# Expert block rows regrouped in DRAM scratch so each partition's rows of a group are contiguous, with scatter and gather indices remapped to match

A Trainium2 kernel in raw Bass, reviewed for correctness before it was run.

## The reference

~~~python
import numpy as np
import jax
import jax.numpy as jnp
def _softmax(x, axis=-1):
    return jax.nn.softmax(x, axis=axis)
def _gelu(x):
    return jax.nn.gelu(x, approximate=True)
def _silu(x):
    return jax.nn.silu(x)
def _sigmoid(x):
    return jax.nn.sigmoid(x)
def _layernorm(x, axis=-1, eps=1e-05):
    m = jnp.mean(x, axis=axis, keepdims=True)
    v = jnp.var(x, axis=axis, keepdims=True)
    return (x - m) / jnp.sqrt(v + eps)
def _scatter_add(tgt, idx, src, axis=0):
    return tgt.at[idx].add(src)
def _segment_sum(src, seg, n):
    return jax.ops.segment_sum(src, seg, n)
kernel_name = 'mk_macaron_d1_jaxref_r8_0ead74'
def setup_inputs(seed: int=0):
    np.random.seed(seed)
    _w = jnp.asarray
    def _L0_attn_setup():
        import jax, jax.numpy as jnp
        import numpy as np
        D_MODEL = 128
        EXPAND = 2
        D_STATE = 128
        D_CONV = 4
        HEADDIM = 64
        CHUNK = 64
        D_INNER = EXPAND * D_MODEL
        NHEADS = D_INNER // HEADDIM
        CONV_DIM = D_INNER + 2 * D_STATE
        D_IN_PROJ = 2 * D_INNER + 2 * D_STATE + NHEADS
        EPS = 1e-05
        def _segsum(a):
            T = a.shape[-1]
            cs = jnp.cumsum(a, -1)
            ss = cs[..., :, None] - cs[..., None, :]
            mask = jnp.tril(jnp.ones((T, T), dtype=bool))
            return jnp.where(mask, ss, -jnp.inf)
        def _ssd(xdt, A, Bm, Cm):
            b, l, h, p = xdt.shape
            c = l // CHUNK
            xr = xdt.reshape(b, c, CHUNK, h, p)
            Ar = A.reshape(b, c, CHUNK, h).transpose(0, 3, 1, 2)
            Br = Bm.reshape(b, c, CHUNK, -1)
            Cr = Cm.reshape(b, c, CHUNK, -1)
            Acs = jnp.cumsum(Ar, -1)
            Lmat = jnp.exp(_segsum(Ar))
            Y_diag = jnp.einsum('bcln,bcsn,bhcls,bcshp->bclhp', Cr, Br, Lmat, xr)
            decay_states = jnp.exp(Acs[..., -1:] - Acs)
            states = jnp.einsum('bcln,bhcl,bclhp->bchpn', Br, decay_states, xr)
            A_last = jnp.pad(Acs[..., -1], ((0, 0), (0, 0), (1, 0)))
            decay_chunk = jnp.exp(_segsum(A_last))
            states = jnp.concatenate([jnp.zeros_like(states[:, :1]), states], axis=1)
            new_states = jnp.einsum('bhzc,bchpn->bzhpn', decay_chunk, states)
            prev = new_states[:, :-1]
            Y_off = jnp.einsum('bcln,bchpn,bhcl->bclhp', Cr, prev, jnp.exp(Acs))
            return (Y_diag + Y_off).reshape(b, l, h, p)
        key = jax.random.key(seed)
        ks = jax.random.split(key, 8)
        B, L = (4, 256)
        x = jax.random.normal(ks[0], (B, L, D_MODEL), dtype=jnp.float32)
        W_in = jax.random.normal(ks[1], (D_IN_PROJ, D_MODEL), dtype=jnp.float32) * 0.02
        conv_w = jax.random.normal(ks[2], (CONV_DIM, D_CONV), dtype=jnp.float32) * 0.2
        conv_b = jax.random.normal(ks[3], (CONV_DIM,), dtype=jnp.float32) * 0.02
        dt = jax.random.uniform(ks[4], (NHEADS,), minval=0.001, maxval=0.1)
        dt_bias = (dt + jnp.log(-jnp.expm1(-dt))).astype(jnp.float32)
        A_log = jnp.log(jax.random.uniform(ks[5], (NHEADS,), minval=1.0, maxval=16.0)).astype(jnp.float32)
        Dskip = jnp.ones((NHEADS,), dtype=jnp.float32)
        norm_w = jnp.ones((D_INNER,), dtype=jnp.float32)
        W_out = jax.random.normal(ks[6], (D_MODEL, D_INNER), dtype=jnp.float32) * 0.02
        ln_g = jnp.ones((D_MODEL,), dtype=jnp.float32)
        ln_b = jnp.zeros((D_MODEL,), dtype=jnp.float32)
        return {'x': x, 'W_in': W_in, 'conv_w': conv_w, 'conv_b': conv_b, 'dt_bias': dt_bias, 'A_log': A_log, 'Dskip': Dskip, 'norm_w': norm_w, 'W_out': W_out, 'ln_g': ln_g, 'ln_b': ln_b}
    _L0_attn_in = _L0_attn_setup()
    def _L0_ffn_setup():
        import jax, jax.numpy as jnp
        import numpy as np
        HIDDEN = 128
        NUM_EXPERTS = 8
        TOP_K = 2
        B, S = (4, 128)
        key = jax.random.key(seed)
        ks = jax.random.split(key, 8)
        H, E = (HIDDEN, NUM_EXPERTS)
        sc = lambda fan_in: 1.0 / np.sqrt(fan_in)
        x = jax.random.normal(ks[0], (B, S, H), dtype=jnp.float32)
        Wr = jax.random.uniform(ks[1], (H, E), minval=-sc(H), maxval=sc(H), dtype=jnp.float32)
        br = jax.random.uniform(ks[2], (E,), minval=-sc(H), maxval=sc(H), dtype=jnp.float32)
        W1 = jax.random.uniform(ks[3], (E, H, 2 * H), minval=-sc(H), maxval=sc(H), dtype=jnp.float32)
        b1 = jax.random.uniform(ks[4], (E, 2 * H), minval=-sc(H), maxval=sc(H), dtype=jnp.float32)
        W2 = jax.random.uniform(ks[5], (E, 2 * H, H), minval=-sc(2 * H), maxval=sc(2 * H), dtype=jnp.float32)
        b2 = jax.random.uniform(ks[6], (E, H), minval=-sc(2 * H), maxval=sc(2 * H), dtype=jnp.float32)
        return {'x': x, 'Wr': Wr, 'br': br, 'W1': W1, 'b1': b1, 'W2': W2, 'b2': b2}
    _L0_ffn_in = _L0_ffn_setup()
    _d = {'L0_attn_x': _L0_attn_in['x'], 'L0_attn_W_in': _L0_attn_in['W_in'], 'L0_attn_conv_w': _L0_attn_in['conv_w'], 'L0_attn_conv_b': _L0_attn_in['conv_b'], 'L0_attn_dt_bias': _L0_attn_in['dt_bias'], 'L0_attn_A_log': _L0_attn_in['A_log'], 'L0_attn_Dskip': _L0_attn_in['Dskip'], 'L0_attn_norm_w': _L0_attn_in['norm_w'], 'L0_attn_W_out': _L0_attn_in['W_out'], 'L0_attn_ln_g': _L0_attn_in['ln_g'], 'L0_attn_ln_b': _L0_attn_in['ln_b'], 'L0_ffn_Wr': _L0_ffn_in['Wr'], 'L0_ffn_br': _L0_ffn_in['br'], 'L0_ffn_W1': _L0_ffn_in['W1'], 'L0_ffn_b1': _L0_ffn_in['b1'], 'L0_ffn_W2': _L0_ffn_in['W2'], 'L0_ffn_b2': _L0_ffn_in['b2']}
    _x0 = _d['L0_attn_x']
    _d['L0_attn_x'] = jax.random.normal(jax.random.fold_in(jax.random.key(seed), 1), (32, 256, 128), dtype=_x0.dtype)
    del _x0
    return _d
def reference(L0_attn_x, L0_attn_W_in, L0_attn_conv_w, L0_attn_conv_b, L0_attn_dt_bias, L0_attn_A_log, L0_attn_Dskip, L0_attn_norm_w, L0_attn_W_out, L0_attn_ln_g, L0_attn_ln_b, L0_ffn_Wr, L0_ffn_br, L0_ffn_W1, L0_ffn_b1, L0_ffn_W2, L0_ffn_b2):
    def _L0_attn_ref(x, W_in, conv_w, conv_b, dt_bias, A_log, Dskip, norm_w, W_out, ln_g, ln_b):
        import jax, jax.numpy as jnp
        import numpy as np
        D_MODEL = 128
        EXPAND = 2
        D_STATE = 128
        D_CONV = 4
        HEADDIM = 64
        CHUNK = 64
        D_INNER = EXPAND * D_MODEL
        NHEADS = D_INNER // HEADDIM
        CONV_DIM = D_INNER + 2 * D_STATE
        D_IN_PROJ = 2 * D_INNER + 2 * D_STATE + NHEADS
        EPS = 1e-05
        def _segsum(a):
            T = a.shape[-1]
            cs = jnp.cumsum(a, -1)
            ss = cs[..., :, None] - cs[..., None, :]
            mask = jnp.tril(jnp.ones((T, T), dtype=bool))
            return jnp.where(mask, ss, -jnp.inf)
        def _ssd(xdt, A, Bm, Cm):
            b, l, h, p = xdt.shape
            c = l // CHUNK
            xr = xdt.reshape(b, c, CHUNK, h, p)
            Ar = A.reshape(b, c, CHUNK, h).transpose(0, 3, 1, 2)
            Br = Bm.reshape(b, c, CHUNK, -1)
            Cr = Cm.reshape(b, c, CHUNK, -1)
            Acs = jnp.cumsum(Ar, -1)
            Lmat = jnp.exp(_segsum(Ar))
            Y_diag = jnp.einsum('bcln,bcsn,bhcls,bcshp->bclhp', Cr, Br, Lmat, xr)
            decay_states = jnp.exp(Acs[..., -1:] - Acs)
            states = jnp.einsum('bcln,bhcl,bclhp->bchpn', Br, decay_states, xr)
            A_last = jnp.pad(Acs[..., -1], ((0, 0), (0, 0), (1, 0)))
            decay_chunk = jnp.exp(_segsum(A_last))
            states = jnp.concatenate([jnp.zeros_like(states[:, :1]), states], axis=1)
            new_states = jnp.einsum('bhzc,bchpn->bzhpn', decay_chunk, states)
            prev = new_states[:, :-1]
            Y_off = jnp.einsum('bcln,bchpn,bhcl->bclhp', Cr, prev, jnp.exp(Acs))
            return (Y_diag + Y_off).reshape(b, l, h, p)
        B, L, _ = x.shape
        mu = jnp.mean(x, -1, keepdims=True)
        var = jnp.mean((x - mu) ** 2, -1, keepdims=True)
        xn = (x - mu) * jax.lax.rsqrt(var + EPS) * ln_g + ln_b
        zxbcdt = xn @ W_in.T
        z = zxbcdt[..., :D_INNER]
        xBC = zxbcdt[..., D_INNER:D_INNER + CONV_DIM]
        dt_raw = zxbcdt[..., D_INNER + CONV_DIM:]
        xp = jnp.pad(xBC, ((0, 0), (D_CONV - 1, 0), (0, 0)))
        conv = conv_b + sum((xp[:, k:k + L, :] * conv_w[:, k] for k in range(D_CONV)))
        xBC = jax.nn.silu(conv)
        xs = xBC[..., :D_INNER]
        Bm = xBC[..., D_INNER:D_INNER + D_STATE]
        Cm = xBC[..., D_INNER + D_STATE:]
        dt = jax.nn.softplus(dt_raw + dt_bias)
        A = -jnp.exp(A_log)
        xh = xs.reshape(B, L, NHEADS, HEADDIM)
        y = _ssd(xh * dt[..., None], dt * A, Bm, Cm)
        y = y + Dskip[None, None, :, None] * xh
        y = y.reshape(B, L, D_INNER)
        y = y * jax.nn.silu(z)
        y = y * jax.lax.rsqrt(jnp.mean(y * y, -1, keepdims=True) + EPS) * norm_w
        y = y @ W_out.T
        return y + x
    def _L0_ffn_ref(x, Wr, br, W1, b1, W2, b2):
        import jax, jax.numpy as jnp
        import numpy as np
        HIDDEN = 128
        NUM_EXPERTS = 8
        TOP_K = 2
        B, S = (4, 128)
        B_, S_, H = x.shape
        xf = x.reshape(-1, H)
        logits = xf @ Wr + br
        topk_w, topk_idx = jax.lax.top_k(logits, TOP_K)
        topk_w = jax.nn.softmax(topk_w, axis=-1)
        gate = jnp.sum(jax.nn.one_hot(topk_idx, NUM_EXPERTS, dtype=xf.dtype) * topk_w[..., None], axis=1)
        h = jax.nn.relu(jnp.einsum('th,ehf->etf', xf, W1) + b1[:, None, :])
        y = jnp.einsum('etf,efh->eth', h, W2) + b2[:, None, :]
        out = jnp.einsum('te,eth->th', gate, y)
        return out.reshape(B_, S_, H)
    x = L0_attn_x
    x = x + 0.5 * _L0_ffn_ref(_layernorm(x, axis=-1), L0_ffn_Wr, L0_ffn_br, L0_ffn_W1, L0_ffn_b1, L0_ffn_W2, L0_ffn_b2)
    x = x + _L0_attn_ref(_layernorm(x, axis=-1), L0_attn_W_in, L0_attn_conv_w, L0_attn_conv_b, L0_attn_dt_bias, L0_attn_A_log, L0_attn_Dskip, L0_attn_norm_w, L0_attn_W_out, L0_attn_ln_g, L0_attn_ln_b)
    x = x + 0.5 * _L0_ffn_ref(_layernorm(x, axis=-1), L0_ffn_Wr, L0_ffn_br, L0_ffn_W1, L0_ffn_b1, L0_ffn_W2, L0_ffn_b2)
    return x
_drawn_inputs = setup_inputs
def setup_inputs(seed=0):
    import zlib
    import numpy as np
    out = dict(_drawn_inputs(seed))
    spreads = {'L0_attn_Dskip': (1.0, 0.2),
     'L0_attn_norm_w': (1.0, 0.577),
     'L0_attn_ln_g': (1.0, 0.2),
     'L0_attn_ln_b': (0.0, 0.386)}
    factors = {'L0_attn_dt_bias': 8.0, 'L0_attn_A_log': 8.0, 'L0_ffn_b1': 5.118, 'L0_ffn_b2': 2.844}
    for name, (base, spread) in spreads.items():
        noise = np.random.default_rng([zlib.crc32(name.encode()), seed]).standard_normal(out[name].shape)
        drawn = base * np.exp(spread * noise) if base else spread * noise
        out[name] = jnp.asarray(drawn.astype(out[name].dtype))
    for name, factor in factors.items():
        out[name] = (out[name] * factor).astype(out[name].dtype)
    return out
~~~

## The kernel before

This version passed the check below.

Parts that the change does not touch are left out, as marked.

~~~python
from contextlib import ExitStack
from itertools import chain
import concourse.bass as bass
from concourse import mybir
ALU = mybir.AluOpType
ACT = mybir.ActivationFunctionType
AX = mybir.AxisListType
F32 = mybir.dt.float32
BF16 = mybir.dt.bfloat16
I32 = mybir.dt.int32
ENGINE = mybir.EngineType
P = 128
D = 128
D_INNER = 256
NHEADS = 4
HEADDIM = D_INNER // NHEADS
NSTATE = 128
D_CONV = 4
NEXP = 8
FF = 256
EPS = 1e-5
SEQ = 256
CH = SEQ // P
BW = 4
TW = BW * CH
ROWS_BOUND = (2 * TW * P + NEXP * (P - 1)) // P
GROUP = 4
IN_FLIGHT = 3
RING = GROUP * IN_FLIGHT
NB = -(-ROWS_BOUND // RING) * RING
GROUPS = NB // GROUP
ROUNDS = NB // RING
ZCOL, XCOL, DTCOL = 0, D_INNER, 2 * D_INNER + 2 * NSTATE
NPROJ = DTCOL + NHEADS
MAGIC = 0x5F3759DF
HUGE = 3.0e38
class Chain:
    def __init__(self, eng, sem, base):
        self.eng, self.sem, self.base, self.k = eng, sem, base, 0
    def mark(self, ins):
        ins.then_inc(self.sem, 1)
        self.k += 1
    def settle(self):
        self.eng.wait_ge(self.sem, self.base + self.k)
    def link(self, ins):
        self.mark(ins)
        yield
        self.settle()
def advance(side, pieces=1):
    for _ in range(pieces):
        next(side, None)
def alternate(a, b):
    live = [a, b]
    while live:
        for chain_ in list(live):
            if next(chain_, live) is live:
                live.remove(chain_)
            else:
                yield
def finish(side):
    for _ in side:
        pass
RSQRT_STEPS = 12
DISPATCH_STEPS = 2 * TW + 1 + RSQRT_STEPS + 30
MIX0_STEPS = 3 * TW + 2 * RSQRT_STEPS + 17
SCAN_STEPS = 2 * BW + 1 + RSQRT_STEPS
COMBINE_STEPS = TW
def build_program(nc, x, w_in_t, conv_w, conv_b, dt_bias, a_log, dskip, norm_w, w_out_t,
                  ln_g, ln_b, wr, br, w1, b1, w2, b2, out):
    n_seq = x.shape[0]
    NT = n_seq * SEQ // P
    NW = NT // TW
    assert NT == NW * TW and NW > 4
    x_rows = x.rearrange("b (c p) d -> p (b c) d", p=P)
    out_rows = out.rearrange("b (c p) d -> p (b c) d", p=P)
    sorted_in = [nc.dram_tensor(f"sorted_in{p}", [NB * P, D], F32, kind="Internal").ap() for p in range(2)]
    sorted_out = [nc.dram_tensor(f"sorted_out{p}", [NB * P, D], F32, kind="Internal").ap() for p in range(2)]
    w1_dram = nc.dram_tensor("w1_dram", [NEXP, P, FF + 2], F32, kind="Internal").ap()
    cs_dram = nc.dram_tensor("cs_rows", [CH * BW * NHEADS, P], F32, kind="Internal").ap()
    with ExitStack() as ctx:
        def sb(name, shape, dt=F32):
            return ctx.enter_context(nc.sbuf_tensor(name, shape, dt))
        def sem(name):
            return ctx.enter_context(nc.semaphore(name))
        ident = sb("ident", [P, P])
        upper = sb("upper", [P, P])
        below_bf = sb("below_bf", [P, P], BF16)
        ones = sb("ones", [P, P])
        ones_bf = sb("ones_bf", [P, P], BF16)
        causal = sb("causal", [P, 3, P])
        expert_rev = sb("expert_rev", [P, TW, NEXP])
        tile_start = sb("tile_start", [P, NEXP, TW])
        block_no = sb("block_no", [1, NB, NEXP])
        not_first = sb("not_first", [P, NEXP, TW])
        itmp = sb("itmp", [P, NB * NEXP], I32)
        w_in_sb = sb("w_in_sb", [P, NPROJ])
        w_out_sb = sb("w_out_sb", [P, 2, D])
        conv_w_sb = sb("conv_w_sb", [P, 4, D_CONV])
        conv_b_sb = sb("conv_b_sb", [P, 4])
        dtb_sb = sb("dtb_sb", [P, NHEADS])
        aneg_sb = sb("aneg_sb", [P, NHEADS])
        dskip_sb = sb("dskip_sb", [P, 2])
        normw_sb = sb("normw_sb", [P, 2])
        lng_sb = sb("lng_sb", [P, 1])
        lnb_sb = sb("lnb_sb", [P, 1])
        wr_pad = sb("wr_pad", [P, 64])
        br_sb = sb("br_sb", [P, NEXP])
        w2_sb = sb("w2_sb", [P, 2 * NEXP, D])
        b2_part = [sb(f"b2_part{i}", [1, NEXP * D], BF16) for i in range(3)]
        b2_parts = sb("b2_parts", [3, NEXP, D], BF16)
        X = sb("X", [P, NT, D])
        stats = sb("stats", [P, TW, 6])
        mv = sb("mv", [P, TW, 2])
        rs_v = sb("rs_v", [P, TW])
        rs_i = sb("rs_i", [P, TW], I32)
        rs_h = sb("rs_h", [P, TW])
        rs_t = sb("rs_t", [P, TW])
        rs_y = sb("rs_y", [P, TW], I32)
        mix_stats = sb("mix_stats", [P, TW, 6])
        mix_mv = sb("mix_mv", [P, TW, 2])
        mix_v = sb("mix_v", [P, TW])
        mix_i = sb("mix_i", [P, TW], I32)
        mix_h = sb("mix_h", [P, TW])
        mix_t = sb("mix_t", [P, TW])
        mix_y = sb("mix_y", [P, TW], I32)
        fin_v = sb("fin_v", [P, TW])
        fin_i = sb("fin_i", [P, TW], I32)
        fin_h = sb("fin_h", [P, TW])
        fin_t = sb("fin_t", [P, TW])
        fin_y = sb("fin_y", [P, TW], I32)
        xn = sb("xn", [P, 2, TW, D])
        xnT = sb("xnT", [P, TW * P])
        lg = sb("lg", [P, TW, NEXP])
        lg2 = sb("lg2", [P, TW, NEXP])
        sc = sb("sc", [P, TW, NEXP])
        oh = sb("oh", [P, 2, TW, NEXP])
        chosen = sb("chosen", [P, TW, NEXP], BF16)
        mx = sb("mx", [P, 4, TW])
        dm = sb("dm", [P, TW])
        ex = sb("ex", [P, TW])
        incl = sb("incl", [P, NEXP, TW])
        rank = sb("rank", [P, NEXP, TW])
        cmp = sb("cmp", [P, NEXP, TW])
        nblk = sb("nblk", [P, NEXP])
        bend = sb("bend", [P, NEXP])
        bstart = sb("bstart", [P, NEXP])
        bcmp = sb("bcmp", [1, NB, NEXP])
        bsum = sb("bsum", [1, NB])
        pos = sb("pos", [P, 2, TW])
        idx = sb("idx", [P, 2, 2, TW], I32)
        gate = sb("gate", [P, 2, 2, TW])
        block_expert = sb("block_expert", [1, 2, NB], I32)
        xb = sb("xb", [P, RING, D])
        w1b = sb("w1b", [P, RING, FF + 2])
        xbT = sb("xbT", [P, 2, P])
        hb = sb("hb", [P, 2, 2, P])
        yb = sb("yb", [P, RING, D])
        yg = sb("yg", [P, 2, TW, D])
        un = sb("un", [P, TW, D])
        unT = sb("unT", [P, TW * P])
        r1 = sb("r1", [P, TW])
        dtx = sb("dtx", [P, CH, BW, NHEADS])
        dta = sb("dta", [P, CH, BW, NHEADS])
        dte = sb("dte", [P, CH, BW, NHEADS])
        dtu = sb("dtu", [P, CH, BW, NHEADS])
        dtl = sb("dtl", [P, CH, BW, NHEADS])
        dtr = sb("dtr", [P, CH, BW, NHEADS])
        dt_t = sb("dt_t", [P, CH, BW, NHEADS])
        a_t = sb("a_t", [P, CH, BW, NHEADS])
        cs_t = sb("cs_t", [P, CH * BW * NHEADS])
        ncs_t = sb("ncs_t", [P, CH, BW, NHEADS])
        cs_r = sb("cs_r", [CH * BW * NHEADS, P])
        csb = sb("csb", [P, CH, BW * NHEADS, P])
        acc = sb("acc", [P, 3, 2 * SEQ])
        xbc = sb("xbc", [P, 4, BW * SEQ])
        zs = sb("zs", [P, 2, BW * SEQ])
        xdt = sb("xdt", [P, 2, CH, NHEADS, HEADDIM])
        gm = sb("gm", [P, 2, 3, P])
        decay = sb("decay", [P, 2, 3 * NHEADS * P])
        w1_whole = decay[:].rearrange("p j a -> p (j a)")[:, 0:NEXP * (FF + 2)].rearrange("p (e f) -> p e f", e=NEXP)
        w1_rows, w1_bias = w1_whole[:, :, 0:FF], w1_whole[:, :, FF:FF + 2]
        b2_row, b2_rest = (zs[0:1, i, 0:NEXP * D] for i in range(2))
        yz = sb("yz", [P, 2, 2, SEQ])
        sq = sb("sq", [P, 2, 2, SEQ])
        o_sb = sb("o_sb", [P, BW, 2 * D + 2 * 64])
        bank = [ctx.enter_context(nc.psum_tensor(f"bank{i}", [P, 512], F32)) for i in range(8)]
        def per_slot(name):
            return [sem(f"{name}_slot{p}") for p in range(2)]
        def per_group(name):
            return [[sem(f"{name}_slot{p}_group{s}") for s in range(IN_FLIGHT)] for p in range(2)]
        router_loaded = sem("router_loaded")
        weights_loaded = sem("weights_loaded")
        pool_consts = sem("pool_consts")
        pool_fill = sem("pool_fill")
# ... lines 195 to 212 left out
        d_rank = per_slot("d_rank")
        d_plan = per_slot("d_plan")
        scattered = per_slot("scattered")
        w1_loaded = per_group("w1_loaded")
# ... lines 217 to 264 left out
        WEIGHT_DMAS = 15
        POOL_CONSTS = 10
# ... lines 267 to 276 left out
        def expert_of(eng, p, b):
            return nc.values_load(block_expert[0:1, p, b:b + 1], engines=[eng], min_val=0, max_val=NEXP - 1,
                                  skip_runtime_bounds_check_because="the routing's minimum keeps it in 0 to NEXP - 1")
        T_BANKS, H_BANKS, Y_BANKS = ((0,), (0, 1)), (2, 3), ((4,), (4, 5))
        PROJECT_BANKS = (1, 5, 7)
        PROJECT_TILES = [("xBC", i, q) for q in range(2) for i in range(4)] + [("z", m, q) for q in range(2) for m in range(2)]
        def decay_view(s):
            first = s[:, 0:NHEADS * SEQ].rearrange("p (h l) -> p h l", h=NHEADS)
            second = s[:, NHEADS * SEQ:].rearrange("p (h l) -> p h l", h=NHEADS)
            return first, second
        LOOP_FROM, LOOP_TO = 2, NW - 2
        def has(v):
            return not isinstance(v, int) or 0 <= v < NW
        def served(v, p):
            if isinstance(v, int):
                return min(v + 1, NW - 1) if p == 0 else max(v - 1, 0)
            return v + 1 if p == 0 else v - 1
        def wait_past(eng, semaphore, value):
            if not isinstance(value, int) or value > 0:
# ... lines 296 to 304 left out
            last_steps()
        block = ctx.enter_context(nc.Block())
        @block.sync
        def _(sp):
            def load_x(v):
                sp.dma_start(X[:, bass.ds(v * TW, TW), :], x_rows[:, bass.ds(v * TW, TW), :]).then_inc(x_loaded, 16)
            load_x(0)
            sp.wait_ge(pool_fill, 1)
            sp.dma_start(wr_pad[:, 0:NEXP], wr).then_inc(router_loaded, 16)
            sp.dma_start(br_sb[:], br.partition_broadcast(P)).then_inc(router_loaded, 16)
            loads = [
                (w1_rows, w1.rearrange("e h f -> h e f")), (w1_bias, b1),
                (b2_row, b2.rearrange("e d -> (e d)").unsqueeze(0)),
                (lng_sb[:], ln_g), (lnb_sb[:], ln_b),
                (dtb_sb[:], dt_bias.partition_broadcast(P)), (aneg_sb[:], a_log.partition_broadcast(P)),
                (conv_w_sb[:], conv_w), (conv_b_sb[:], conv_b), (normw_sb[:], norm_w),
                (w2_sb[:], w2.rearrange("e (m p) n -> p (e m) n", p=P)),
                (w_in_sb[:], w_in_t), (w_out_sb[:], w_out_t.rearrange("(m p) n -> p m n", p=P)),
                *((dskip_sb[64 * g:64 * g + 64, :], dskip[g].partition_broadcast(64)) for g in range(2)),
            ]
            assert len(loads) == WEIGHT_DMAS
            for dst, src in loads:
                sp.dma_start(dst, src).then_inc(weights_loaded, 16)
            sp.wait_ge(pool_fill, 2)
            zero = yg[:].rearrange("p k i d -> p (k i) d")
            for p in (1, 0):
                rows = sorted_in[p].rearrange("(k p) d -> p k d", p=P)
                for a in range(0, NB, 2 * TW):
                    k = min(2 * TW, NB - a)
                    sp.dma_start(rows[:, a:a + k, :], zero[:, 0:k, :]).then_inc(sorted_zeroed[p], 16)
            sp.wait_ge(weights_loaded, 16 * WEIGHT_DMAS)
            sp.dma_start(w1_dram.rearrange("e h f -> h e f"), w1_whole).then_inc(w1_stored, 16)
            load_x(1)
            sp.wait_ge(w1_stored, 16)
            sp.wait_ge(b2_split, 5)
            for i in range(3):
                sp.dma_start(b2_parts[i:i + 1].rearrange("p e d -> p (e d)"), b2_part[i][:]).then_inc(b2_ready, 16)
            def wait_sp(semaphore, value):
                wait_past(sp, semaphore, value)
                step_past(sp, sp_past)
            def experts_of(p, g):
                return [expert_of(ENGINE.SP, p, GROUP * g + a) for a in range(GROUP)]
            def rows_of(dram, g):
                return dram[g * GROUP * P:(g + 1) * GROUP * P, :].rearrange("(a p) d -> p a d", p=P)
            def load(p, g, experts):
                s = g % IN_FLIGHT
                sp.dma_start(xb[:, GROUP * s:GROUP * s + GROUP, :], rows_of(sorted_in[p], g)).then_inc(xb_loaded[p][s], 16)
                for a, e in enumerate(experts):
                    sp.dma_start(w1b[:, GROUP * s + a, :], w1_dram[bass.ds(e, 1)].rearrange("a h f -> (a h) f")).then_inc(w1_loaded[p][s], 16)
            def store(v, p, g):
                s = g % IN_FLIGHT
                wait_sp(e_y[p], v * NB + GROUP * (g + 1))
                sp.dma_start(rows_of(sorted_out[p], g), yb[:, GROUP * s:GROUP * s + GROUP, :]).then_inc(y_stored[p][s], 16)
            def sources_ready(v, p):
                wait_sp(d_plan[p], v + 1)
                wait_sp(scattered[p], 256 * (v + 1))
            def first_loads(v, p):
                sources_ready(v, p)
                for g in range(IN_FLIGHT):
                    load(p, g, experts_of(p, g))
            def store_decays(w):
                wait_sp(cs_loaded, 16 * w)
                wait_sp(m_csr, w + 1)
                sp.dma_start(cs_dram, cs_r[:]).then_inc(cs_stored, 16)
            def spread_decays(w):
                wait_sp(cs_stored, 16 * (w + 1))
                sp.dma_start(csb[:].rearrange("p c k l -> p (c k l)"),
                             cs_dram.rearrange("r l -> (r l)").partition_broadcast(P)).then_inc(cs_loaded, 16)
            def store_out(w, p, combines):
                wait_sp(c_x[p], TW * combines)
                sp.dma_start(out_rows[:, bass.ds(w * TW, TW), :],
                             X[:, bass.ds(w * TW, TW), :]).then_inc(out_stored, 16)
            def experts(v, p, next_v, w=None):
                if w is not None:
                    store_decays(w)
                wait_sp(gathered[p], 256 * v)
                coming = experts_of(p, IN_FLIGHT)
                for g in range(GROUPS):
                    ahead = g + IN_FLIGHT
                    if ahead == GROUPS and next_v is not None:
                        sources_ready(next_v, 1 - p)
                        coming = experts_of(1 - p, 0)
                    store(v, p, g)
                    if g == 1 and w is not None:
                        spread_decays(w)
                    if ahead < GROUPS:
                        load(p, ahead, coming)
                        if ahead + 1 < GROUPS:
                            coming = experts_of(p, ahead + 1)
                    elif next_v is not None:
                        load(1 - p, ahead - GROUPS, coming)
                        if ahead + 1 < GROUPS + IN_FLIGHT:
                            coming = experts_of(1 - p, ahead + 1 - GROUPS)
            def step(k):
                if has(k + 1):
                    if not has(k - 2):
                        first_loads(k, 0)
                        load_x(k + 2)
                    experts(k, 0, None, k)
                else:
                    store_decays(k)
# ... lines 406 to 410 left out
                first_loads(k, 1)
                experts(k, 1, k + 1 if has(k + 2) else None)
            first_loads(0, 1)
            experts(0, 1, None)
            wait_sp(d_plan[0], 1)
            load_x(2)
            first_loads(0, 0)
            experts(0, 0, None)
            store_decays(0)
            spread_decays(0)
# ... lines 421 to 426 left out
            first_loads(NW - 1, 0)
            experts(NW - 1, 0, None)
            store_out(NW - 2, 1, NW)
            store_out(NW - 1, 0, NW)
            sp.wait_ge(out_stored, 16 * NW)
        @block.gpsimd
        def _(pool):
# ... lines 434 to 460 left out
            def scatter(v, p):
                pool.wait_ge(d_plan[p], v + 1)
                pool.wait_ge(sorted_zeroed[p], 16 * -(-NB // (2 * TW)))
                wait_past(pool, e_T[p], v * NB)
                step_past(pool, pool_past)
                for k in range(2):
                    for i in range(TW):
                        pool.indirect_dma_start(
                            out=sorted_in[p], out_offset=bass.IndirectOffsetOnAxis(ap=idx[:, p, k, i:i + 1], axis=0),
                            in_=xn[:, p, i, :], in_offset=None).then_inc(scattered[p], 16)
            def gather(v, p, other):
                for s in range(IN_FLIGHT):
# ... lines 473 to 476 left out
                for k in range(2):
                    for i in range(TW):
                        pool.indirect_dma_start(
                            out=yg[:, k, i, :], out_offset=None, in_=sorted_out[p],
                            in_offset=bass.IndirectOffsetOnAxis(ap=idx[:, p, k, i:i + 1], axis=0)).then_inc(gathered[p], 16)
            def step(k):
                if has(k - 2):
# ... lines 484 to 503 left out
        def _(act):
# ... lines 505 to 627 left out
            ROUTE_AT = (11, 13, 22)
            PROJECT_AT = (1, 3) + tuple(range(5, 23))
            PREPARE_AT = (1, 15, 17, 19, 20, 22)
# ... lines 631 to 639 left out
        def _(pe):
            def small_banks_free(plans0, plans1, prepared):
                wait_past(pe, d_plan[0], plans0)
                wait_past(pe, d_plan[1], plans1)
                wait_past(pe, m_chain, prepared * MIX0_STEPS)
                wait_past(pe, m_csr, prepared)
# ... lines 646 to 695 left out
            def experts(v, p, done, side, at, second=iter(()), second_at=()):
                t_banks, y_banks = T_BANKS[p], Y_BANKS[p]
                pe.wait_ge(d_plan[p], v + 1)
                def turn_x(b):
                    if b % GROUP == 0:
                        pe.wait_ge(xb_loaded[p][b % RING // GROUP], 16 * (ROUNDS * v + b // RING + 1))
                    if b >= len(t_banks):
                        pe.wait_ge(e_xT[p], v * NB + b + 1 - len(t_banks))
                    pe.transpose(bank[t_banks[b % len(t_banks)]][:, 0:P], xb[:, b % RING, :], ident[:]).then_inc(e_T[p], 1)
                def up(b):
                    if b % GROUP == 0:
                        pe.wait_ge(w1_loaded[p][b % RING // GROUP], 16 * GROUP * (ROUNDS * v + b // RING + 1))
                    pe.wait_ge(e_xT[p], v * NB + b + 1)
                    if b >= 2:
# ... lines 710 to 716 left out
                def down(b):
# ... lines 718 to 730 left out
                    mm.then_inc(e_Y[p], 1)
                numbers = [None, None]
                turn_x(0)
                turn_x(1)
# ... lines 735 to 831 left out
            ROUTE_AT = (10, 12, 14, 19)
            PROJECT_AT = (0, 2, 4, 6, 8, 10, 12, 14, 16, 18, 20, 21)
            PREPARE_AT = (15, 16, 18, 21, 22)
# ... lines 835 to 843 left out
        def _(dve):
            def rsqrt(ch, bufs):
                v, i, h, t, yi = (b[:] for b in bufs)
                y = yi.bitcast(F32)
                yield from ch.link(dve.tensor_scalar(i, v.bitcast(I32), 1, None, ALU.logical_shift_right))
                yield from ch.link(dve.tensor_scalar(yi, i, -1.0, float(MAGIC), ALU.mult, ALU.add))
                yield from ch.link(dve.tensor_scalar(h, v, -0.5, None, ALU.mult))
                for _ in range(3):
                    yield from ch.link(dve.tensor_tensor(t, y, y, ALU.mult))
# ... lines 853 to 857 left out
            def x_tile(w, i):
                return X[:, bass.ds(w * TW + i, 1), :].rearrange("p a d -> p (a d)")
            def moments(ch, w, stats, mv, var_eps):
                for i in range(TW):
                    ch.mark(dve.bn_stats(stats[:, i, :], x_tile(w, i)))
                    yield
                ch.settle()
                step_past(dve, dve_past)
                for i in range(TW):
                    ch.mark(dve.bn_aggr(mv[:, i, :], stats[:, i, :]))
                    yield
                ch.settle()
                yield from ch.link(dve.tensor_scalar(var_eps[:], mv[:, :, 1], EPS, None, ALU.add))
            def over_experts(a):
                return a.unsqueeze(2).broadcast_to([P, TW, NEXP])
            def route(v, p, other):
                w = served(v, p)
                if p == 0 or isinstance(v, int) and v == 0:
                    dve.wait_ge(x_loaded, 16 * (w + 1))
                    step_past(dve, dve_past)
                ch = Chain(dve, d_chain[p], v * DISPATCH_STEPS)
                stats_, mv_, bufs = (mix_stats, mix_mv, prep) if p == 0 else (stats, mv, rs)
                yield from moments(ch, w, stats_, mv_, bufs[0])
# ... lines 881 to 887 left out
                dve.wait_ge(d_logits[p], v + 1)
                logits = bank[6][:].rearrange("p (i e) -> p i e", i=TW)[:, :, 0:NEXP]
                yield from ch.link(dve.tensor_tensor(lg[:], logits, br_sb[:].unsqueeze(1).broadcast_to([P, TW, NEXP]),
                                                     ALU.add))
                src = lg
                for k in range(2):
                    yield from ch.link(dve.tensor_reduce(mx[:, 2 * k, :], src[:], AX.X, ALU.max))
                    yield from ch.link(dve.tensor_tensor(sc[:], src[:], over_experts(mx[:, 2 * k, :]), ALU.is_equal))
                    yield from ch.link(dve.tensor_tensor(sc[:], sc[:], expert_rev[:], ALU.mult))
                    yield from ch.link(dve.tensor_reduce(mx[:, 2 * k + 1, :], sc[:], AX.X, ALU.max))
                    yield from ch.link(dve.tensor_tensor(oh[:, k], expert_rev[:], over_experts(mx[:, 2 * k + 1, :]),
                                                         ALU.is_equal))
                    if k == 0:
                        yield from ch.link(dve.scalar_tensor_tensor(lg2[:], oh[:, 0], -HUGE, lg[:], ALU.mult, ALU.add))
                        src = lg2
                dve.tensor_tensor(chosen[:], oh[:, 0], oh[:, 1], ALU.add).then_inc(d_chosen[p], 1)
                dve.tensor_tensor(dm[:], mx[:, 2, :], mx[:, 0, :], ALU.subtract).then_inc(d_margin[p], 1)
                yield
                def places():
                    dve.wait_ge(d_rank[p], v + 1)
                    before = bank[6][:, 0:64].rearrange("p (e i) -> p e i", e=NEXP)
                    total = bank[6][:, 64:128].rearrange("p (e i) -> p e i", e=NEXP)
                    yield from ch.link(dve.tensor_tensor_scan(incl[:].rearrange("p e i -> p (e i)"),
                                                              not_first[:].rearrange("p e i -> p (e i)"),
                                                              bank[6][:, 64:128], 0.0, ALU.mult, ALU.add))
                    yield from ch.link(dve.tensor_tensor(rank[:], incl[:], total, ALU.subtract))
                    yield from ch.link(dve.tensor_tensor(rank[:], rank[:], before, ALU.add))
                    yield from ch.link(dve.tensor_tensor(cmp[:], incl[:, :, TW - 1:TW].broadcast_to([P, NEXP, TW]),
                                                         tile_start[:], ALU.is_gt))
                    yield from ch.link(dve.tensor_reduce(nblk[:], cmp[:], AX.X, ALU.add))
                    yield from ch.link(dve.tensor_tensor_scan(bend[:], ones[:, 0:NEXP], nblk[:], 0.0, ALU.mult, ALU.add))
                    yield from ch.link(dve.tensor_tensor(bstart[:], bend[:], nblk[:], ALU.subtract))
                    yield from ch.link(dve.scalar_tensor_tensor(rank[:], bstart[:].unsqueeze(2).broadcast_to([P, NEXP, TW]),
                                                                float(P), rank[:], ALU.mult, ALU.add))
                    by_tile = rank[:].rearrange("p e i -> p i e")
                    for k in range(2):
                        yield from ch.link(dve.tensor_tensor(sc[:], oh[:, k], by_tile, ALU.mult))
                        yield from ch.link(dve.tensor_reduce(pos[:, k, :], sc[:], AX.X, ALU.add))
                    yield from ch.link(dve.tensor_tensor(bcmp[:], bend[0:1, :].unsqueeze(1).broadcast_to([1, NB, NEXP]),
                                                         block_no[:], ALU.is_le))
                    yield from ch.link(dve.tensor_reduce(bsum[:], bcmp[:], AX.X, ALU.add))
                    wait_past(dve, gathered[p], 256 * v)
                    ch.mark(dve.tensor_scalar(block_expert[0:1, p, :], bsum[:], float(NEXP - 1), None, ALU.min))
                    dve.tensor_copy(idx[:, p], pos[:]).then_inc(d_plan[p], 1)
                    yield
                if p == 0:
                    yield from places()
                    yield from other
                else:
                    yield from alternate(other, places())
                dve.wait_ge(d_exp[p], v + 1)
                yield from ch.link(dve.tensor_scalar(rs_t[:], ex[:], 2.0, 2.0, ALU.mult, ALU.add))
                yield from ch.link(dve.reciprocal(gate[:, p, 0, :], rs_t[:]))
                yield from ch.link(dve.tensor_tensor(gate[:, p, 1, :], gate[:, p, 0, :], ex[:], ALU.mult))
                assert ch.k == DISPATCH_STEPS, ch.k
                dve.wait_ge(d_plan[p], v + 1)
                step_past(dve, dve_past)
            def combine(v, p):
                w = served(v, p)
                ch = Chain(dve, c_chain[p], v * COMBINE_STEPS)
                dve.wait_ge(gathered[p], 256 * (v + 1))
                for i in range(TW):
                    ch.mark(dve.scalar_tensor_tensor(x_tile(w, i), yg[:, 0, i, :], gate[:, p, 0, i:i + 1],
                                                     x_tile(w, i), ALU.mult, ALU.add))
                    yield
                ch.settle()
                for i in range(TW):
                    dve.scalar_tensor_tensor(x_tile(w, i), yg[:, 1, i, :], gate[:, p, 1, i:i + 1],
                                             x_tile(w, i), ALU.mult, ALU.add).then_inc(c_x[p], 1)
                    yield
                dve.wait_ge(c_x[p], TW * (v + 1))
                step_past(dve, dve_past)
                assert ch.k == COMBINE_STEPS
            def prepare(v):
                ch = Chain(dve, m_chain, v * MIX0_STEPS)
                step_past(dve, dve_past)
                yield from moments(ch, v, mix_stats, mix_mv, mix_v)
                yield from rsqrt(ch, prep)
                y = mix_y[:].bitcast(F32)
                yield from ch.link(dve.tensor_copy(r1[:], y))
                yield from ch.link(dve.tensor_tensor(mix_t[:], r1[:], r1[:], ALU.mult))
                yield from ch.link(dve.tensor_tensor(mix_v[:], mix_t[:], mix_mv[:, :, 1], ALU.mult))
                yield from ch.link(dve.tensor_scalar(mix_v[:], mix_v[:], EPS, None, ALU.add))
                yield from rsqrt(ch, prep)
                yield from ch.link(dve.tensor_tensor(mix_h[:], r1[:], y, ALU.mult))
                for i in range(TW):
                    dve.tensor_scalar(un[:, i, :], x_tile(v, i), mix_mv[:, i, 0:1], mix_h[:, i:i + 1],
                                      ALU.subtract, ALU.mult).then_inc(m_u, 1)
                    yield
                yield from ch.link(dve.scalar_tensor_tensor(mix_t[:], mix_mv[:, :, 0], -1.0, r1[:], ALU.mult, ALU.mult))
                yield from ch.link(dve.tensor_scalar(mix_v[:], r1[:], 1.0, None, ALU.add))
                dve.wait_ge(m_u, TW * (v + 1))
                for i in range(TW):
                    ch.mark(dve.tensor_scalar(x_tile(v, i), x_tile(v, i), mix_v[:, i:i + 1], mix_t[:, i:i + 1],
                                              ALU.mult, ALU.add))
                    yield
                dve.wait_ge(m_dt, v + 1)
                raw = bank[7][:].rearrange("p (j c f) -> p c j f", j=BW, c=CH)[:, :, :, 64 - NHEADS:64]
                for c in range(CH):
                    ch.mark(dve.tensor_tensor(dtx[:, c], raw[:, c], dtb_sb[:].unsqueeze(1).broadcast_to([P, BW, NHEADS]),
                                              ALU.add))
                yield
                ch.settle()
                dve.scalar_tensor_tensor(dta[:], dtx[:], -1.0, dtx[:], ALU.mult, ALU.max).then_inc(m_abs, 1)
                yield
                dve.wait_ge(m_exp, v + 1)
                dve.tensor_scalar(dtu[:], dte[:], 1.0, None, ALU.add).then_inc(m_one, 1)
                yield
                dve.wait_ge(m_one, v + 1)
                ch.mark(dve.reciprocal(dtr[:], dtu[:]))
                yield from ch.link(dve.tensor_scalar(dta[:], dtu[:], -1.0, None, ALU.add))
                yield from ch.link(dve.scalar_tensor_tensor(dta[:], dta[:], -1.0, dte[:], ALU.mult, ALU.add))
                yield from ch.link(dve.tensor_tensor(dta[:], dta[:], dtr[:], ALU.mult))
# ... lines 1001 to 1009 left out
                dve.tensor_copy(cs_t[:], sums).then_inc(m_cst, 1)
                yield from ch.link(dve.tensor_scalar(ncs_t[:].rearrange("p c j h -> p (c j h)"), sums, -1.0, None,
                                                     ALU.mult))
                step_past(dve, dve_past)
                assert ch.k == MIX0_STEPS, ch.k
            def prepare_weights():
                dve.wait_ge(weights_loaded, 16 * WEIGHT_DMAS)
                dve.wait_ge(fixed_act, 1)
                dve.tensor_scalar(aneg_sb[:], aneg_sb[:], -1.0, None, ALU.mult).then_inc(fixed_dve, 1)
                for m in range(2):
                    dve.tensor_scalar(w_out_sb[:, m, :], w_out_sb[:, m, :], normw_sb[:, m:m + 1], None,
                                      ALU.mult).then_inc(fixed_dve, 1)
                rest = b2_row
# ... lines 1023 to 1030 left out
            def experts(v, p, done, sides):
                y_banks = Y_BANKS[p]
                def rows(b):
                    dve.wait_ge(e_Y[p], v * NB + b + 1)
                    s = b % RING
                    if b % GROUP == 0 and b >= RING:
                        dve.wait_ge(y_stored[p][s // GROUP], 16 * (ROUNDS * v + b // RING))
                    elif b % GROUP == 0:
                        for q in range(2):
                            wait_past(dve, y_stored[q][s // GROUP], 16 * ROUNDS * done[q])
                    dve.tensor_copy(yb[:, s, :], bank[y_banks[b % len(y_banks)]][:, 0:P]).then_inc(e_y[p], 1)
                for b in range(NB):
# ... lines 1043 to 1065 left out
            def mixer(w, side):
# ... lines 1067 to 1086 left out
                def gated(j):
                    dve.wait_ge(b_Y, BW * w + j + 1)
                    wait_past(dve, b_O, BW * w + j - 1)
                    for m in range(2):
                        t = slice(SEQ * j, SEQ * j + SEQ)
                        ch.mark(dve.scalar_tensor_tensor(yz[:, j % 2, m, :], xbc[:, m, t], dskip_sb[:, m:m + 1],
                                                         bank[2 + j % 2][:, SEQ * m:SEQ * m + SEQ], ALU.mult, ALU.add))
                    advance(side, GATED_SIDE[j][0])
                    ch.settle()
                    dve.tensor_tensor(yz[:, j % 2], yz[:, j % 2], zs[:, :, SEQ * j:SEQ * j + SEQ],
                                      ALU.mult).then_inc(b_yz, 1)
# ... lines 1098 to 1156 left out
            NORM, CHOICE = 2 * TW + 1 + RSQRT_STEPS + TW, 13 + 14
            WEIGHTS_SIDE = ((0, 0), (2, 4), (1, 2), (2, 2))
            GATED_SIDE = ((2, 2), (0, 0), (2, 2), (2, 4))
            assert sum(map(sum, WEIGHTS_SIDE + GATED_SIDE)) == CHOICE
            ROUTE_RATE = [6, 6, 4, 4, 3, 3, 3, 3, 3, 2, 0, 0, 0, 0, 3, 3, 4, 3, 0] + [6] * (NB - 19)
            TAP_RATE = [0, 0] + [2, 1] * 8 + [0] * (NB - 18)
            NORM_RATE = [0] * 10 + [4, 4, 4, 3, 3, 3, 3, 3, 3, 3, 2, 2] + [0] * (NB - 22)
            assert sum(NORM_RATE) == NORM
            PREPARE_RATE = [5] * 4 + [11, 11, 12, 8, 8, 8, 9, 9] + [4] * 6 + [5] * (NB - 18)
# ... lines 1166 to 1182 left out
def kernel(**inputs):
# ... lines 1184 to 1186 left out
    def col(v, m):
        v = np.asarray(v)
        return np.ascontiguousarray(np.moveaxis(v.reshape(m, P, *v.shape[1:]), 0, 1))
    a = {k.removeprefix("L0_"): np.asarray(v) for k, v in inputs.items()}
    arrays = {
# ... lines 1192 to 1201 left out
    args = {n: nc.dram_tensor(f"in_{n}", v.shape, mybir.dt.from_np(v.dtype), kind="ExternalInput").ap()
            for n, v in arrays.items()}
    out = nc.dram_tensor("out", a["attn_x"].shape, F32, kind="ExternalOutput").ap()
    build_program(nc, out=out, **args)
    result = run_bass_kernel_spmd(nc, [{f"in_{n}": v for n, v in arrays.items()}], core_ids=[0])
    return result.results[0]["out"]
~~~

## The change

The sorted token scratch is read and written in groups of four 128-row blocks. The change stores the four rows that one partition needs side by side, so that a group load or store moves one 2 KiB run per partition instead of four 512-byte runs. The routing plan turns each token's sorted position into this layout with integer masks and shifts on VectorE before it publishes `idx`. The step count of the dispatch chain grows by the operations added.

~~~diff
--- before.py
+++ after.py
@@ -60,9 +60,9 @@
 def finish(side):
     for _ in side:
         pass
 RSQRT_STEPS = 12
-DISPATCH_STEPS = 2 * TW + 1 + RSQRT_STEPS + 30
+DISPATCH_STEPS = 2 * TW + 1 + RSQRT_STEPS + 35
 MIX0_STEPS = 3 * TW + 2 * RSQRT_STEPS + 17
 SCAN_STEPS = 2 * BW + 1 + RSQRT_STEPS
 COMBINE_STEPS = TW
 def build_program(nc, x, w_in_t, conv_w, conv_b, dt_bias, a_log, dskip, norm_w, w_out_t,
@@ -147,8 +147,11 @@
         bcmp = sb("bcmp", [1, NB, NEXP])
         bsum = sb("bsum", [1, NB])
         pos = sb("pos", [P, 2, TW])
         idx = sb("idx", [P, 2, 2, TW], I32)
+        slot = sb("slot", [P, 2, TW], I32)
+        in_block = sb("in_block", [P, 2, TW], I32)
+        in_group = sb("in_group", [P, 2, TW], I32)
         gate = sb("gate", [P, 2, 2, TW])
         block_expert = sb("block_expert", [1, 2, NB], I32)
         xb = sb("xb", [P, RING, D])
         w1b = sb("w1b", [P, RING, FF + 2])
@@ -344,9 +347,9 @@
                 step_past(sp, sp_past)
             def experts_of(p, g):
                 return [expert_of(ENGINE.SP, p, GROUP * g + a) for a in range(GROUP)]
             def rows_of(dram, g):
-                return dram[g * GROUP * P:(g + 1) * GROUP * P, :].rearrange("(a p) d -> p a d", p=P)
+                return dram[g * GROUP * P:(g + 1) * GROUP * P, :].rearrange("(p a) d -> p a d", a=GROUP)
             def load(p, g, experts):
                 s = g % IN_FLIGHT
                 sp.dma_start(xb[:, GROUP * s:GROUP * s + GROUP, :], rows_of(sorted_in[p], g)).then_inc(xb_loaded[p][s], 16)
                 for a, e in enumerate(experts):
@@ -927,9 +930,19 @@
                                                          block_no[:], ALU.is_le))
                     yield from ch.link(dve.tensor_reduce(bsum[:], bcmp[:], AX.X, ALU.add))
                     wait_past(dve, gathered[p], 256 * v)
                     ch.mark(dve.tensor_scalar(block_expert[0:1, p, :], bsum[:], float(NEXP - 1), None, ALU.min))
-                    dve.tensor_copy(idx[:, p], pos[:]).then_inc(d_plan[p], 1)
+                    ch.mark(dve.tensor_copy(slot[:], pos[:]))
+                    ch.settle()
+                    ch.mark(dve.tensor_scalar(in_block[:], slot[:], P - 1, GROUP.bit_length() - 1, ALU.bitwise_and,
+                                              ALU.logical_shift_left))
+                    ch.mark(dve.tensor_scalar(in_group[:], slot[:], P.bit_length() - 1, GROUP - 1, ALU.logical_shift_right,
+                                              ALU.bitwise_and))
+                    ch.settle()
+                    ch.mark(dve.tensor_tensor(in_block[:], in_block[:], in_group[:], ALU.bitwise_or))
+                    ch.mark(dve.tensor_scalar(slot[:], slot[:], -GROUP * P, None, ALU.bitwise_and))
+                    ch.settle()
+                    dve.tensor_tensor(idx[:, p], slot[:], in_block[:], ALU.bitwise_or).then_inc(d_plan[p], 1)
                     yield
                 if p == 0:
                     yield from places()
                     yield from other
~~~

## The check

The check is the build for the chip, then a run in the instruction-level simulator with its race detector on. The run must end, and the outputs must be finite and agree with the reference within bounds. The ways it can end:

A. it passes
B. a data race: two accesses to the same memory (SBUF, PSUM or DRAM) that nothing orders, a PSUM bank conflict among them
C. a semaphore race: a wait that different increments can meet, or an increment or clear that is not ordered with a wait and can change what the wait sees
D. deadlock or hang: instructions wait on each other for ever, whether the build finds the cycle, the simulator stops, or the run times out
E. NaN or inf turns up in an output or on the way
F. wrong values: finite, but they differ from the reference by more than the check allows
G. a read of memory that was never written or still holds another tile's data, or an access out of bounds
H. the build refuses the kernel: no space, an operand or instruction that the hardware rules do not allow, or a check of the builder such as low-precision accumulation
I. the chip stops the program with an error

## The review, before the run

**Index map.** A sorted position has block `b = pos >> 7`, partition `pos & 127`, group `b >> 2` and place `a = b & 3`. The view `"(p a) d -> p a d", a=GROUP` puts that row at `512*g + 4*p + a`.
- `in_block` is `(slot & 127) << 2`, because `GROUP.bit_length() - 1` is 2. It covers bits 2 to 8.
- `in_group` is `(slot >> 7) & 3`, because `P.bit_length() - 1` is 7. It covers bits 0 and 1.
- `slot & -512` keeps bits 9 and up, so the three fields are disjoint and OR equals addition.
- Example: `pos` 1000 is block 7, partition 104, group 1, `a` 3. The code gives 512 | 416 | 3 = 931, and the view gives 512 + 416 + 3 = 931.
- The map permutes rows within a 512-row group. With NB = 24 every index stays below 3072.

**Both directions agree.** `load` and `store` both use `rows_of`. Scatter and gather both use `idx[:, p, k, i:i + 1]`. `block_expert` still goes by block number, and `xb[:, GROUP * s + a]` still holds block `4g + a`. Zeroing covers all of `sorted_in` whatever the row order, so padding rows stay finite.

**Chain counts.** The new marks are the `slot` copy, `in_block`, `in_group`, the first OR and the mask of `slot`. That is five, matching 30 → 35. The last OR increments `d_plan`, as the old copy did. The dispatch total goes from 59 to 64, and the bases `v * DISPATCH_STEPS` follow. Over eight waves `d_chain` reaches 512, well under the 2048 that `scattered` already reaches.

**Yield counts.** The new code adds no `yield`. `CHOICE`, `NORM` and the rate tables therefore still advance the side chains to the same points.

**Hazards on VectorE.**
- The copy into `slot` is settled before its two readers. Both readers are settled before `slot` is masked in place.
- The OR into `in_block` and the mask of `slot` touch different tensors. Both are settled before the last OR reads them.
- The three scratch tensors are shared by both parities, as `pos` and `sc` are. `route` ends with `dve.wait_ge(d_plan[p], v + 1)`, so the last readers finish before another route writes them.
- In `alternate(other, places())` the added block runs without a break, and nothing else names these tensors.

**`idx` and `block_expert` reuse.** `wait_past(dve, gathered[p], 256 * v)` still precedes both writes, so old gathers have finished. `d_plan` now fires after a settle that covers the `block_expert` mark, which is stricter than before.

**DRAM ordering.** Each group still covers the same 512-row range. Loads wait for `scattered[p]` at 256·(v+1), which is 16 DMAs × 16. Scatter waits for `e_T[p]`. Neither condition depends on the order inside a group.

**Deadlock.** The added waits are VectorE waiting on its own earlier instructions. No wait across engines is added.

**Space and shapes.** The declared SBUF tensors add up to about 203.5 KB per partition, and the three new ones take 192 bytes. The trn2 SBUF page of the Trainium skill gives about 208 KiB usable. The DMA shapes are still [128, 4, 128] on both sides.

**Numerics.** `pos` is a small exact integer in fp32, so the copy to int32 is exact. The new ops are all bitwise on int32. The Trainium skill's page on DVE scalar operands says bit operations work on raw 32-bit lanes and immediates are raw patterns. `rsqrt` already uses an integer immediate with a shift on int32.

**Least trusted place.** `dve.tensor_scalar(slot[:], slot[:], -GROUP * P, None, ALU.bitwise_and)` has the only negative integer immediate in the code shown. If the builder or the simulator took immediates as unsigned, it would be refused or clamped, and a clamp to 0 would send every group to group 0. As int32 bits, -512 is 0xFFFFFE00, which is the intended mask. The paired ops are both of the bitwise kind, so no arithmetic is mixed in.

Chances: A 89%, B 2%, C 1%, D 1%, E 0.5%, F 2.5%, G 1%, H 2.5%, I 0.5%.

Forecast: A

## The result

The version passed the check. It also gave the right result on a Trainium2 chip.

## Which parts matter

Each of these was run through the same check:

- the change without its part at lines 64 to 64 (from `DISPATCH_STEPS = 2 * TW + 1 + RSQRT_STEPS + 30`) of the kernel before: was refused by the build ("AssertionError: 64 /   line 301, in run_steps: first_steps() /   line 1154, in first_steps: finish(first)")
- the change without its part at lines 931 to 931 (from `dve.tensor_copy(idx[:, p], pos[:]).then_inc(d_plan[p], 1)`) of the kernel before: was refused by the build ("AssertionError: 59 /   line 301, in run_steps: first_steps() /   line 1144, in first_steps: finish(first)")

## Why

**The index map and the view.** Scatter writes row `idx`, and `load` reads through `"(p a) d -> p a d", a=GROUP`. These must name the same row for each token.

A sorted position holds the partition in bits 0 to 6, the place in the group in bits 7 and 8, and the group from bit 9. The view puts that row at `512*g + 4*p + a`.
- `P - 1, GROUP.bit_length() - 1, ALU.bitwise_and, ALU.logical_shift_left` gives `4*p`.
- `P.bit_length() - 1, GROUP - 1` with shift and then mask gives `a`.
- `slot & -512` gives `512*g`.

The fields do not overlap, so the two ORs add them. Position 1000 goes to row 931 on both sides. The map permutes rows inside one 512-row group, so every index stays below `NB * P` = 3072.

**Why a mismatch would matter.** `store` uses the same `rows_of` and gather the same `idx`, so a token always gets back the row it was scattered to. What has to be right is the block in which that row is computed, because `block_expert` picks the weights by block. With the new indices and the old view, many tokens would go through another block, often with another expert's weights. That would give finite wrong values (not run).

**The step count.** The change adds five marks: the copy, two field extractions, one OR and one mask. `DISPATCH_STEPS` goes from 59 to 64 with them.

Two runs show that the count must agree. Without the new constant the build stopped with "AssertionError: 64". Without the new chain of operations it stopped with "AssertionError: 59". These values fit `assert ch.k == DISPATCH_STEPS, ch.k`.

The assertion protects `Chain(dve, d_chain[p], v * DISPATCH_STEPS)`. With a base of 59 and 64 marks per wave, a settle in the second wave could pass five marks early (not run).

**Dependent operations on VectorE.** Each value read by a later step is behind `ch.settle()`: the copy before its two readers, both readers before the in-place mask, and the OR and mask before the last OR. The pair between two settles never touches what the other writes. Dropping one settle would leave a same-engine read after write with nothing between the two, which the Trainium skill's page on VectorE reports as stale on trn2 (not run here).

**Publishing.** The last OR still carries `.then_inc(d_plan[p], 1)`. The preceding settle includes the mark on `block_expert`, so both results are complete when SP and Pool pass `d_plan`. `wait_past(dve, gathered[p], 256 * v)` still stands before either is overwritten.

**Scratch shared by both parities.** `slot`, `in_block` and `in_group` have no parity index. `route` ends with `dve.wait_ge(d_plan[p], v + 1)`, which covers their last readers.

**DRAM order.** A group covers the same 512 rows as before, so the waits on `scattered`, `e_T` and `y_stored` protect the same ranges.

**What stays open.** Both reduced versions were refused by the build before any instruction ran, so they say nothing of the layout or the settles. The view without the indices under a matching step count, or one settle less, was not run. No timing is given, so a gain from longer runs per partition is not shown.

## On a chip

The result states that this version also gave the right values on a Trainium2 chip, so nothing is left open on the values of that run. It gives neither the number of chip runs nor a time, so rare timing-dependent faults and the speed rest on nothing shown; the settles in the code are what guards against a stale same-engine read on VectorE.

## The review in hindsight

The forecast was A and the version passed. The deciding step was writing a sorted position as bit fields, comparing them with `512*g + 4*p + a`, and then checking that scatter, gather, load and store all go through the same two definitions.

The count of five marks, "matching 30 → 35", was borne out by both refused runs, whose printed values are the 64 and 59 the review gives as dispatch totals. The review did not connect that count to the build assertion `assert ch.k == DISPATCH_STEPS, ch.k`, which turns a miscount into a refusal.

The place it trusted least, the immediate `-GROUP * P` under `ALU.bitwise_and`, held in the simulator and on the chip.

## What to carry to other kernels

When a DRAM layout changes, write the old position as bit fields, derive the new row from the view, and check one number through both; then confirm that every reader and writer of that memory uses the changed view or the changed index, or, like the zero fill here, does not depend on the row order. When instructions are added to a chain whose waits start from a precomputed count per trip, count the new marks against the constant: both runs that changed only one side were refused. An assertion on that count at build time is cheap and catches the slip before any run.
